# Reordering of the step schedule: bias preparation, first attention normalisation and transposes, and the clustered-FFN softmax and mask steps

A Trainium2 kernel in raw Bass, reviewed for correctness before it was run.

## The reference

~~~python
import numpy as np
import jax
import jax.numpy as jnp
def _softmax(x, axis=-1):
    return jax.nn.softmax(x, axis=axis)
def _gelu(x):
    return jax.nn.gelu(x, approximate=True)
def _silu(x):
    return jax.nn.silu(x)
def _sigmoid(x):
    return jax.nn.sigmoid(x)
def _layernorm(x, axis=-1, eps=1e-05):
    m = jnp.mean(x, axis=axis, keepdims=True)
    v = jnp.var(x, axis=axis, keepdims=True)
    return (x - m) / jnp.sqrt(v + eps)
def _scatter_add(tgt, idx, src, axis=0):
    return tgt.at[idx].add(src)
def _segment_sum(src, seg, n):
    return jax.ops.segment_sum(src, seg, n)
kernel_name = 'mk_hybrid_d1_jaxref_r8_364c13'
def setup_inputs(seed: int=0):
    np.random.seed(seed)
    _w = jnp.asarray
    def _L0_attn_a_setup():
        import math
        import jax, jax.numpy as jnp
        import numpy as np
        IN_F, OUT_F, HID = (512, 512, 512)
        WINDOW, STRIPES = (6, 3)
        def make_sparse_mask(n_in=IN_F, n_out=OUT_F, window=WINDOW, stripes=STRIPES):
            m = np.zeros((n_in, n_out), dtype=np.float32)
            stride = int(math.sqrt(n_in))
            for k in range(stripes):
                ps = stride * k
                for i in range(0, n_in, window):
                    m[ps + i:ps + i + window, i:i + window] = 1.0
            mb = m.astype(bool)
            return jnp.asarray((mb | mb.T).astype(np.float32))
        key = jax.random.key(seed)
        k1, k2, k3, k4 = jax.random.split(key, 4)
        scale = 1.0 / math.sqrt(IN_F)
        x = jax.random.normal(k1, (8, 96, IN_F), dtype=jnp.float32)
        w1 = jax.random.normal(k2, (HID, IN_F), dtype=jnp.float32) * scale
        w2 = jax.random.normal(k3, (OUT_F, HID), dtype=jnp.float32) * scale
        b2 = jax.random.normal(k4, (OUT_F,), dtype=jnp.float32) * scale
        return {'x': x, 'w1': w1, 'w2': w2, 'b2': b2, 'sparse_mask': make_sparse_mask()}
    _L0_attn_a_in = _L0_attn_a_setup()
    def _L0_attn_b_setup():
        import jax, jax.numpy as jnp
        import numpy as np
        H = 512
        D = H // 4
        key = jax.random.key(seed)
        k1, k2, k3, k4, k5 = jax.random.split(key, 5)
        x = jax.random.normal(k1, (4, 512, H), dtype=jnp.float32)
        s_in = 1.0 / np.sqrt(H)
        Wqkv = jax.random.normal(k2, (H, 3 * D), dtype=jnp.float32) * s_in
        bqkv = jax.random.normal(k3, (3 * D,), dtype=jnp.float32) * 0.01
        Wo = jax.random.normal(k4, (D, H), dtype=jnp.float32) * (1.0 / np.sqrt(D))
        bo = jax.random.normal(k5, (H,), dtype=jnp.float32) * 0.01
        return {'x': x, 'Wqkv': Wqkv, 'bqkv': bqkv, 'Wo': Wo, 'bo': bo}
    _L0_attn_b_in = _L0_attn_b_setup()
    def _L0_ffn_setup():
        import jax, jax.numpy as jnp
        import numpy as np
        IN_F = 512
        OUT_F = 512
        N_CLUSTERS = 64
        THRESHOLD = 0.01
        TEMPERATURE = 0.1
        BATCH, SEQ = (4, 256)
        key = jax.random.key(seed)
        k1, k2, k3, k4, k5 = jax.random.split(key, 5)
        s = 1.0 / np.sqrt(IN_F)
        return {'input': jax.random.normal(k1, (BATCH, SEQ, IN_F), dtype=jnp.float32), 'weight': jax.random.normal(k2, (OUT_F, IN_F), dtype=jnp.float32) * s, 'bias': jax.random.uniform(k3, (OUT_F,), dtype=jnp.float32, minval=-s, maxval=s), 'centroids': jax.random.normal(k4, (N_CLUSTERS, IN_F), dtype=jnp.float32) * s, 'assignments': jax.random.randint(k5, (OUT_F,), 0, N_CLUSTERS, dtype=jnp.int32)}
    _L0_ffn_in = _L0_ffn_setup()
    _d = {'L0_attn_a_x': _L0_attn_a_in['x'], 'L0_attn_a_w1': _L0_attn_a_in['w1'], 'L0_attn_a_w2': _L0_attn_a_in['w2'], 'L0_attn_a_b2': _L0_attn_a_in['b2'], 'L0_attn_a_sparse_mask': _L0_attn_a_in['sparse_mask'], 'L0_attn_b_Wqkv': _L0_attn_b_in['Wqkv'], 'L0_attn_b_bqkv': _L0_attn_b_in['bqkv'], 'L0_attn_b_Wo': _L0_attn_b_in['Wo'], 'L0_attn_b_bo': _L0_attn_b_in['bo'], 'L0_ffn_weight': _L0_ffn_in['weight'], 'L0_ffn_bias': _L0_ffn_in['bias'], 'L0_ffn_centroids': _L0_ffn_in['centroids'], 'L0_ffn_assignments': _L0_ffn_in['assignments']}
    _x0 = _d['L0_attn_a_x']
    _d['L0_attn_a_x'] = jax.random.normal(jax.random.fold_in(jax.random.key(seed), 1), (4, 512, 512), dtype=_x0.dtype)
    del _x0
    return _d
def reference(L0_attn_a_x, L0_attn_a_w1, L0_attn_a_w2, L0_attn_a_b2, L0_attn_a_sparse_mask, L0_attn_b_Wqkv, L0_attn_b_bqkv, L0_attn_b_Wo, L0_attn_b_bo, L0_ffn_weight, L0_ffn_bias, L0_ffn_centroids, L0_ffn_assignments):
    def _L0_attn_a_ref(x, w1, w2, b2, sparse_mask):
        import math
        import jax, jax.numpy as jnp
        import numpy as np
        IN_F, OUT_F, HID = (512, 512, 512)
        WINDOW, STRIPES = (6, 3)
        def make_sparse_mask(n_in=IN_F, n_out=OUT_F, window=WINDOW, stripes=STRIPES):
            m = np.zeros((n_in, n_out), dtype=np.float32)
            stride = int(math.sqrt(n_in))
            for k in range(stripes):
                ps = stride * k
                for i in range(0, n_in, window):
                    m[ps + i:ps + i + window, i:i + window] = 1.0
            mb = m.astype(bool)
            return jnp.asarray((mb | mb.T).astype(np.float32))
        attn = jnp.einsum('ds,td->st', w1, w2) * sparse_mask
        y = jnp.einsum('bds,st->bdt', x, attn) + b2
        return jax.nn.gelu(y, approximate=False)
    def _L0_attn_b_ref(x, Wqkv, bqkv, Wo, bo):
        import jax, jax.numpy as jnp
        import numpy as np
        H = 512
        D = H // 4
        B, S, C = x.shape
        d = C // 4
        qkv = jnp.einsum('bsc,cf->bsf', x, Wqkv) + bqkv
        qkv = qkv.reshape(B, S, 3, d)
        q, k, v = (qkv[:, :, 0], qkv[:, :, 1], qkv[:, :, 2])
        scale = 1.0 / jnp.sqrt(jnp.float32(d)).astype(x.dtype)
        attn = jnp.einsum('bqd,bkd->bqk', q, k) * scale
        attn = jax.nn.softmax(attn, axis=-1)
        out = jnp.einsum('bqk,bkd->bqd', attn, v)
        return jnp.einsum('bqd,dc->bqc', out, Wo) + bo
    def _L0_ffn_ref(input, weight, bias, centroids, assignments):
        import jax, jax.numpy as jnp
        import numpy as np
        IN_F = 512
        OUT_F = 512
        N_CLUSTERS = 64
        THRESHOLD = 0.01
        TEMPERATURE = 0.1
        BATCH, SEQ = (4, 256)
        shape = input.shape
        x = input.reshape(-1, shape[-1])
        dots = jax.nn.softmax(x @ centroids.T / TEMPERATURE, axis=-1)
        hits = dots > THRESHOLD
        query_sel = jnp.any(hits, axis=1)
        cluster_sel = jnp.any(hits, axis=0)
        row_sel = cluster_sel[assignments]
        dense = x @ weight.T + bias
        out = jnp.where(query_sel[:, None] & row_sel[None, :], dense, jnp.zeros((), dense.dtype))
        return out.reshape(*shape[:-1], -1)
    x = L0_attn_a_x
    x = x + _L0_attn_a_ref(_layernorm(x, axis=-1), L0_attn_a_w1, L0_attn_a_w2, L0_attn_a_b2, L0_attn_a_sparse_mask)
    x = x + _L0_ffn_ref(_layernorm(x, axis=-1), L0_ffn_weight, L0_ffn_bias, L0_ffn_centroids, L0_ffn_assignments)
    x = x + _L0_attn_b_ref(_layernorm(x, axis=-1), L0_attn_b_Wqkv, L0_attn_b_bqkv, L0_attn_b_Wo, L0_attn_b_bo)
    x = x + _L0_ffn_ref(_layernorm(x, axis=-1), L0_ffn_weight, L0_ffn_bias, L0_ffn_centroids, L0_ffn_assignments)
    return x
_drawn_inputs = setup_inputs
def setup_inputs(seed=0):
    import zlib
    import numpy as np
    out = dict(_drawn_inputs(seed))
    spreads = {}
    factors = {'L0_attn_b_bqkv': 8.0, 'L0_attn_b_bo': 8.0}
    for name, (base, spread) in spreads.items():
        noise = np.random.default_rng([zlib.crc32(name.encode()), seed]).standard_normal(out[name].shape)
        drawn = base * np.exp(spread * noise) if base else spread * noise
        out[name] = jnp.asarray(drawn.astype(out[name].dtype))
    for name, factor in factors.items():
        out[name] = (out[name] * factor).astype(out[name].dtype)
    return out
~~~

## The kernel before

This version passed the check below.

Parts that the change does not touch are left out, as marked.

~~~python
from contextlib import ExitStack
import concourse.bass as bass
from concourse import mybir
F32 = mybir.dt.float32
F32R = mybir.dt.float32r
I32 = mybir.dt.int32
ALU = mybir.AluOpType
ACT = mybir.ActivationFunctionType
AX = mybir.AxisListType
P = 128
NB, S, D = 4, 512, 512
TPB = S // P
NT = NB * TPB
KC = D // P
DH = D // 4
NC = 64
EPS = 1e-5
THRESHOLD = 0.01
INV_TEMPERATURE = 10.0
SCALE = float(DH) ** -0.5
T_BANKS = 4
M_BANKS = 4
FREED_BY_VECTOR = ("attn", "q", "k", "pv", "wo")
def schedule():
    o = []
    def step(*s):
        o.append(s)
    def transposed(what, b, t):
        step("T", what, b, t)
        step("lo", what, b, t)
    def residual(what, stage, b, t):
        step(what, "", b, t)
        step("stats", stage, b, t)
    for c in range(KC):
        step("T", "w2", 0, c)
        step("w1", "", 0, c)
        step("lo", "w2", 0, c)
    for t in range(TPB):
        step("M", "attn", 0, t)
        step("mask_attn", "", 0, t)
        if t:
            step("split_attn", "", 0, t - 1)
            step("norm", 1, 0, t - 1)
        step("stats", 1, 0, t)
    step("T", "x1", 0, 0)
    step("split_attn", "", 0, TPB - 1)
    step("norm", 1, 0, TPB - 1)
    step("lo", "x1", 0, 0)
    for t in range(1, TPB):
        transposed("x1", 0, t)
    step("onehot", "", 0, 0)
    for t in range(TPB):
        step("T", "ffn", 0, t)
        if t >= 2:
            step("T", "x1", 1, t - 2)
        step("M", "y1", 0, t)
        if t:
            residual("x1", 2, 0, t - 1)
        step("lo", "ffn", 0, t)
        if t >= 2:
            step("lo", "x1", 1, t - 2)
        step("stats", 1, 1, t)
        if t:
            step("norm", 1, 1, t - 1)
            if t >= 2:
                step("norm", 2, 0, t - 2)
    transposed("cen", 0, 0)
    for b in range(1, NB):
        for t in range(TPB):
            jobs = []
            if b == 1 and t < 2:
                jobs.append(("x1", 1, t + 2))
            if b == 1 or t + 1 < TPB:
                jobs.append(("x2", b - 1, t + (b > 1)))
            for job in jobs:
                step("T", *job)
            step("M", "y1", b, t)
            if t:
                residual("x1", 2, b, t - 1)
            elif b == 1:
                residual("x1", 2, 0, TPB - 1)
            for job in jobs:
                step("lo", *job)
            if b == 1 and t == 0:
                step("norm", 1, 1, TPB - 1)
                step("norm", 2, 0, TPB - 2)
            elif b == 1 and t == 1:
                step("norm", 2, 0, TPB - 1)
            elif t >= 2:
                step("norm", 2, b, t - 2)
            if b + 1 < NB:
                step("stats", 1, b + 1, t)
                if t:
                    step("norm", 1, b + 1, t - 1)
        step("M", "cl2", b - 1, 0)
        residual("x1", 2, b, TPB - 1)
        step("norm", 2, b, TPB - 2)
        if b + 1 < NB:
            step("norm", 1, b + 1, TPB - 1)
            for t in range(TPB):
                step("T", "x1", b + 1, t)
                if t == TPB - 1:
                    step("T", "x2", b, 0)
                step("M", "dn2", b - 1, t)
                if t == 0:
                    step("norm", 2, b, TPB - 1)
                step("lo", "x1", b + 1, t)
                if t == TPB - 1:
                    step("lo", "x2", b, 0)
                if t == 0:
                    step("T", "tc2", b - 1, 0)
                    step("logit2", "", b - 1, 0)
                if t == 2:
                    step("prob2", "", b - 1, 0)
    clustered(step, transposed, 2)
    for t in range(TPB):
        step("masked", "x2", 0, t)
    for t in range(TPB):
        residual("x2", 3, 0, t)
        if t:
            step("norm", 3, 0, t - 1)
            transposed("x3", 0, t - 1)
    step("norm", 3, 0, TPB - 1)
    transposed("x3", 0, TPB - 1)
    for b in range(NB):
        step("M", "q", b, 0)
        if b:
            residual("x3", 4, b - 1, TPB - 1)
            step("norm", 4, b - 1, TPB - 2)
            transposed("x4", b - 1, 0)
        step("M", "k", b, 0)
        step("lo_q", "", b, 0)
        if b:
            step("norm", 4, b - 1, TPB - 1)
            transposed("x4", b - 1, 1)
        step("M", "v", b, 0)
        step("lo_k", "", b, 0)
        if b + 1 < NB:
            for t in range(TPB):
                step("bias_o", "", b, t)
                step("masked", "x2", b + 1, t)
        else:
            for t in range(TPB):
# ... lines 144 to 154 left out
        if b + 1 < NB:
            residual("x2", 3, b + 1, 0)
        for t in range(TPB):
            step("T", "p", b, t)
            if b + 1 < NB and t >= 2:
                step("T", "x3", b + 1, t - 2)
            if b and (b < NB - 1 or t < 1) and t < TPB - 1:
                step("M", "dn4", b - 1, t)
            step("lo", "p", b, t)
            if b + 1 < NB:
                if t >= 2:
                    step("lo", "x3", b + 1, t - 2)
                step("norm", 3, b + 1, t)
                if t + 1 < TPB:
                    residual("x2", 3, b + 1, t + 1)
            if b and t == 0:
                step("T", "tc4", b - 1, 0)
            if b and t == 0:
                step("logit4", "", b - 1, 0)
            if b and t == 2:
                step("prob4", "", b - 1, 0)
        step("M", "pv", b, 0)
        if b + 1 < NB:
            step("T", "x3", b + 1, TPB - 2)
            if b:
                step("M", "dn4", b - 1, TPB - 1)
            step("lo", "x3", b + 1, TPB - 2)
        step("lo_o", "", b, 0)
        if b + 1 < NB:
            step("T", "x3", b + 1, TPB - 1)
        for t in range(TPB):
            step("M", "wo", b, t)
        if b + 1 < NB:
            step("lo", "x3", b + 1, TPB - 1)
        for t in range(TPB - 1):
            residual("x3", 4, b, t)
            if t:
                step("norm", 4, b, t - 1)
    step("M", "dn4", NB - 2, 1)
    residual("x3", 4, NB - 1, TPB - 1)
    step("norm", 4, NB - 1, TPB - 2)
    clustered(step, transposed, 4)
    outs = [divmod(n if n < NT - 2 * TPB else n + TPB if n < NT - TPB else n - TPB, TPB) for n in range(NT)]
    for out in outs:
        step("masked", "out", *out)
        step("out", "", *out)
    return o
def clustered(step, transposed, stage):
    b, what = NB - 1, f"x{stage}"
    dense, clusters = f"dn{stage}", f"cl{stage}"
    for t in range(TPB):
        if t < 2 and stage == 2:
            step("M", dense, b - 1, t)
        if t == 0:
            step("norm", stage, b, TPB - 1)
        transposed(what, b, t)
        if stage == 2 and t == 0:
            step("T", "tc2", b - 1, 0)
            step("logit2", "", b - 1, 0)
        if stage == 2 and t == 1:
            step("prob2", "", b - 1, 0)
    step("M", clusters, b, 0)
    step("M", dense, b, 0)
    step("T", f"tc{stage}", b, 0)
    step(f"logit{stage}", "", b, 0)
    step("M", dense, b, 1)
    step(f"prob{stage}", "", b, 0)
    step("M", dense, b, 2)
    step(f"best{stage}", "", 0, 0)
    step("M", dense, b, 3)
    step(f"mask{stage}", "", 0, 0)
    step("M", dense, b - 1, 2)
    step("M", dense, b - 1, 3)
def masked_by_vector(kind, b, t):
    return b * TPB + t < TPB and t % 2 == 0 if kind == "x2" else t % TPB == 2
def program(nc, x_d, w1_d, w2_d, b2_d, sparse_d, wqkv_d, bqkv_d, wo_d, bo_d, ffn_d, fb_d, cen_d,
            assign_d, out_d):
    STEPS = schedule()
    T_AT = {}
    M_AT = {}
    for s in STEPS:
        if s[0] == "T":
            T_AT[s[1:]] = len(T_AT)
        if s[0] in ("best2", "best4"):
            T_AT[s[0], 0, 0] = len(T_AT)
        if s[0] in ("mask2", "mask4"):
            M_AT[s[0], 0, 0] = len(M_AT)
        if s[0] == "M":
            M_AT[s[1:]] = len(M_AT)
    M_JOBS = list(M_AT)
    STAT_AT = {s[1:]: n for n, s in enumerate([s for s in STEPS if s[0] == "stats"])}
    MASK_AT = {s[1:]: n for n, s in enumerate([s for s in STEPS if s[0] == "masked" and not masked_by_vector(*s[1:])])}
    BIAS_AT = {s[2:]: n for n, s in enumerate([s for s in STEPS if s[0] == "bias_o"])}
    NORM_AT = {s[1:]: n for n, s in enumerate([s for s in STEPS if s[0] == "norm"])}
    HI_JOBS = [j for j in T_AT if j[0] not in ("tc2", "tc4", "best2", "best4")]
    HI_AT = {j: n for n, j in enumerate(HI_JOBS)}
    SOFT = [(s[0][-1], s[2]) for s in STEPS if s[0] in ("logit2", "logit4")]
    assert list(T_AT.values()) == [T_AT[j] for j in [
        (s[1:] if s[0] == "lo" else ("tc" + s[0][-1], s[2], 0) if s[0] in ("logit2", "logit4") else (s[0], 0, 0))
        for s in STEPS if s[0] in ("lo", "logit2", "logit4", "best2", "best4")]]
    ctx = ExitStack()
    with ctx:
        def sb(name, shape, dt=F32):
            return ctx.enter_context(nc.sbuf_tensor(name, shape, dt))
        def sem(name):
            return ctx.enter_context(nc.semaphore(name))
# ... lines 261 to 332 left out
        t_bank = [ctx.enter_context(nc.psum_tensor(f"t_bank{i}", [P, 512], F32)) for i in range(T_BANKS)]
        m_bank = [ctx.enter_context(nc.psum_tensor(f"m_bank{i}", [P, 512], F32)) for i in range(M_BANKS)]
# ... lines 335 to 400 left out
        def _(sp):
            rows_of = lambda d: d.rearrange("(c p) n -> p c n", p=P)
            def load_x(b):
                sp.dma_start(x_tok[:, b * TPB:(b + 1) * TPB, :], rows_of(x_d[b])).then_inc(ld[f"x{b}"], 16)
            sp.dma_start(w2_raw[:, :, :], rows_of(w2_d)).then_inc(ld["w2"], 16)
            sp.dma_start(w1_raw[:, :, :], rows_of(w1_d)).then_inc(ld["w1"], 16)
            load_x(0)
            sp.dma_start(sparse, rows_of(sparse_d)).then_inc(ld["sparse"], 16)
            sp.dma_start(cen_raw, cen_d).then_inc(ld["cen"], 16)
            sp.wait_ge(t_done, T_AT["w2", 0, KC - 1] + 1)
            sp.dma_start(ffn_raw[:, :, :], rows_of(ffn_d)).then_inc(ld["ffn"], 16)
            load_x(1)
            sp.wait_ge(attn_split, KC)
            sp.dma_start(wo_raw, wo_d).then_inc(ld["wo"], 16)
            sp.dma_start(wqkv_raw, rows_of(wqkv_d)).then_inc(ld["wqkv"], 16)
            load_x(2)
            load_x(3)
            outs = [b * TPB + t for kind, _, b, t in STEPS if kind == "out"]
            for at, n in enumerate(outs):
                sp.wait_ge(out_done, at + 1)
                sp.dma_start(out_d[n // TPB, (n % TPB) * P:(n % TPB + 1) * P, :], x_tok[:, n, :]).then_inc(stored, 16)
            sp.wait_ge(stored, 16 * NT)
        @block.gpsimd
        def _(pool):
            pchained = [0]
            def link(ins):
                pchained[0] += 1
                ins.then_inc(pchain, 1)
                pool.wait_ge(pchain, pchained[0])
            pool.memset(ident[:, :], 0.0).then_inc(pchain, 1)
            pchained[0] += 1
            pool.wait_ge(pchain, 1)
            pool.affine_select(out=ident[:, :], in_=ident[:, :], compare_op=ALU.not_equal, fill=1.0,
                               base=0, pattern=[[-1, P]], channel_multiplier=1).then_inc(consts, 1)
            pool.memset(half[:, :], -0.5).then_inc(consts, 1)
            pool.memset(f32(ones[:, :]), 1.0).then_inc(consts, 1)
            pool.memset(f32(bias1[:, :]), 0.0).then_inc(consts, 1)
            pool.memset(f32(bias2[:, :]), 0.0).then_inc(consts, 1)
            pool.memset(f32(csel[:, :]), 0.0).then_inc(consts, 1)
            pool.memset(best[:, :, :], 0.0).then_inc(consts, 1)
            pool.iota(cluster[:, :], pattern=[[0, 1]], base=0, channel_multiplier=1,
                      allow_small_or_imprecise_dtypes=True).then_inc(consts, 1)
            pool.wait_ge(ld["small"], 96)
            pool.wait_ge(consts, 8)
            for j, bias in enumerate((bias1, bias2)):
                link(pool.tensor_copy(bias[32:33, :], bias_raw[32:33, j, :]))
                link(pool.tensor_copy(bias[0:1, :], bias_raw[0:1, j, :]))
                pool.tensor_tensor(bias[32:33, :], bias_raw[32:33, j, :], f32(bias[32:33, :]),
                                   ALU.subtract).then_inc(bias_split, 1)
                pool.wait_ge(bias_split, j + 1)
            pieces = [("hi", c) for c in range(KC + 1)] + [("lo", c) for c in range(KC + 1)]
            def split_late(part, c):
                if (part, c) == ("hi", 0):
                    pool.wait_ge(ld["wqkv"], 16)
                    pool.wait_ge(ld["wo"], 16)
                if (part, c) == ("lo", 0):
                    pool.wait_ge(late_split, KC + 1)
                raw = wo_raw if c == KC else wqkv_raw[:, c, :]
                hi = wo_hi[:, :] if c == KC else wqkv_hi[:, c, :]
                lo = wo_lo[:, :] if c == KC else wqkv_lo[:, c, :]
                if part == "hi":
                    pool.tensor_copy(hi, raw).then_inc(late_split, 1)
                else:
                    pool.tensor_tensor(lo, raw, f32(hi), ALU.subtract).then_inc(late_split, 1)
            for kind, what, b, t in STEPS:
                n = b * TPB + t
                if kind == "stats":
                    at = STAT_AT[what, b, t]
                    i = (what - 1) * NT + n
                    pool.wait_ge(stats_done, at + 1)
                    link(pool.tensor_scalar(ve[:, i:i + 1], mv[:, i, 1:2], EPS, None, ALU.add))
                    link(pool.tensor_tensor(rstd[:, i:i + 1], ve[:, i:i + 1], half[:, :], ALU.pow))
                    pool.tensor_scalar(nbias[:, i:i + 1], mv[:, i, 0:1], rstd[:, i:i + 1], -1.0, ALU.mult,
                                       ALU.mult).then_inc(rstd_done, 1)
                    if (what == 2 and b >= 1 or what == 1 and b >= 2) and pieces:
                        split_late(*pieces.pop(0))
                elif kind == "masked" and (what, b, t) in MASK_AT:
                    last = "mask2" if what == "x2" else "mask4"
                    pool.wait_ge(*m_freed(M_AT[last, 0, 0]))
                    pool.wait_ge(*m_freed(M_AT["dn2" if what == "x2" else "dn4", b, t]))
                    pool.tensor_tensor(y_tok[:, n, :], y_tok[:, n, :], rows[:, :], ALU.mult).then_inc(y_masked, 1)
                elif kind == "bias_o":
                    pool.wait_ge(norm_done, NORM_AT[3, b, t] + 1)
                    if n == 0:
                        pool.wait_ge(ld["bias"], 16)
                    pool.tensor_tensor(x_tok[:, n, :], x_tok[:, n, :], bo[:, :], ALU.add).then_inc(bo_added, 1)
        @block.scalar
        def _(act):
            act.dma_start(bias_raw[0:1, 0, :], b2_d.rearrange("(a n) -> a n", a=1)).then_inc(ld["small"], 16)
            act.dma_start(bias_raw[32:33, 0, :], b2_d.rearrange("(a n) -> a n", a=1)).then_inc(ld["small"], 16)
            act.dma_start(bias_raw[0:1, 1, :], fb_d.rearrange("(a n) -> a n", a=1)).then_inc(ld["small"], 16)
            act.dma_start(bias_raw[32:33, 1, :], fb_d.rearrange("(a n) -> a n", a=1)).then_inc(ld["small"], 16)
            act.dma_start(bqkv[:, :], bqkv_d.rearrange("(j p) -> p j", p=P),
                          allow_slow_non_contiguous=True).then_inc(ld["small"], 16)
            act.dma_start(assign, assign_d.rearrange("(a n) -> a n", a=1).broadcast_to([P, D])).then_inc(ld["small"], 16)
            act.dma_start(bo[:, :], bo_d.rearrange("(a n) -> a n", a=1).broadcast_to([P, D])).then_inc(ld["bias"], 16)
            for kind, what, b, t in STEPS:
                n = b * TPB + t
                if kind == "w1":
                    if t == 0:
                        act.wait_ge(ld["w1"], 16)
                    act.activation(w1_hi[:, t, :], w1_raw[:, t, :], ACT.Copy).then_inc(w1_hi_done, 1)
                elif kind == "norm":
                    i = (what - 1) * NT + n
                    dst = (xn_odd, xn_even)[(what - 1) % 2]
# ... lines 506 to 508 left out
                    elif what >= 3:
                        act.wait_ge(t_done, T_AT[f"x{what - 2}", NB - 1, t] + 1)
                    act.activation(dst[:, t, :], x_tok[:, n, :], ACT.Identity, bias=nbias[:, i:i + 1],
                                   scale=rstd[:, i:i + 1]).then_inc(norm_done, 1)
                elif kind == "T" and (what, b, t) in HI_AT:
                    j = T_AT[what, b, t]
                    act.wait_ge(t_done, j + 1)
                    if what == "x1" and b >= 1:
                        act.wait_ge(m_done, M_AT["y1", b - 1, t] + 1)
                    elif what == "x2" and b == NB - 1:
                        act.wait_ge(m_done, M_AT["y1", b, t] + 1)
                    elif what == "x2":
                        act.wait_ge(m_done, (M_AT["dn2", b - 1, t] if b else M_AT["attn", 0, KC - 1]) + 1)
                    elif what == "x3":
                        act.wait_ge(m_done, (M_AT["v", b - 1, 0] if b else M_AT["dn2", NB - 1, t]) + 1)
                    elif what == "x4" and b == NB - 1:
                        act.wait_ge(m_done, M_AT["v", b, 0] + 1)
                    elif what == "x4":
                        act.wait_ge(m_done, (M_AT["dn4", b - 1, t] if b else M_AT["dn2", NB - 2, t]) + 1)
                    elif what in ("p", "v") and b >= 1:
                        act.wait_ge(m_done, M_AT["pv", b - 1, 0] + 1)
                    elif what in ("p", "v"):
# ... lines 531 to 535 left out
                elif kind == "M" and what != "attn" and what != "wo":
# ... lines 537 to 559 left out
                    elif what in ("q", "k"):
# ... lines 561 to 563 left out
                        if b == 0 and what == "q":
                            act.wait_ge(ld["small"], 96)
                        act.activation((q_hi, k_hi)[j], bank[:, :], ACT.Identity,
                                       bias=bqkv[:, j:j + 1]).then_inc(m_hi, 1)
                    elif what == "v":
                        if b:
                            act.wait_ge(t_done, T_AT["v", b - 1, 0] + 1)
                        else:
                            act.wait_ge(late_split, 2 * KC + 2)
                        act.activation(vt[:, :], bank[:, :], ACT.Identity, bias=bqkv[:, 2:3]).then_inc(m_act, 1)
                    elif what == "pv":
                        if b:
# ... lines 576 to 587 left out
                elif kind in ("mask2", "mask4"):
                    m = M_AT[kind, 0, 0]
                    act.wait_ge(m_done, m + 1)
                    if kind == "mask4":
                        act.wait_ge(y_masked, sum(s[0] == "x2" for s in MASK_AT))
                        act.wait_ge(x2_done, NT)
                    act.activation(rows[:, :], m_bank[m % M_BANKS][:, :], ACT.Copy).then_inc(m_act, 1)
        @block.vector
        def _(dve):
            chained = [0]
            def link(ins):
                chained[0] += 1
                ins.then_inc(chain, 1)
                dve.wait_ge(chain, chained[0])
            for kind, what, b, t in STEPS:
                n = b * TPB + t
                if kind == "lo":
                    j = T_AT[what, b, t]
                    hi, lo = split_of(what, b, t)
                    dve.wait_ge(t_hi, HI_AT[what, b, t] + 1)
                    dve.tensor_tensor(lo, bank_view(what, t_bank[j % T_BANKS]), f32(hi), ALU.subtract).then_inc(t_free, 1)
                elif kind == "stats":
                    i = (what - 1) * NT + n
                    at = STAT_AT[what, b, t]
                    if what == 1:
                        dve.wait_ge(ld[f"x{b}"], 16)
                    elif what == 4:
                        dve.wait_ge(*m_freed(M_AT["wo", b, t]))
# ... lines 616 to 619 left out
                elif kind == "w1":
                    dve.wait_ge(w1_hi_done, t + 1)
                    dve.tensor_tensor(w1_lo[:, t, :], w1_raw[:, t, :], f32(w1_hi[:, t, :]),
                                      ALU.subtract).then_inc(w1_split, 1)
                elif kind == "mask_attn":
                    m = M_AT["attn", 0, t]
                    if t == 0:
                        dve.wait_ge(ld["sparse"], 16)
                    dve.wait_ge(m_done, m + 1)
                    dve.tensor_tensor(attn_f[:, t, :], m_bank[m % M_BANKS][:, :], sparse[:, t, :],
                                      ALU.mult).then_inc(m_dve, 1)
                elif kind == "split_attn":
                    dve.wait_ge(attn_hi_done, t + 1)
                    dve.tensor_tensor(attn_lo[:, t, :], attn_f[:, t, :], f32(attn_hi[:, t, :]),
                                      ALU.subtract).then_inc(attn_split, 1)
                elif kind == "onehot":
                    dve.wait_ge(consts, 8)
                    dve.wait_ge(ld["small"], 96)
                    dve.tensor_scalar(onehot[:, :], assign, cluster[:, 0:1], None, ALU.is_equal)\
                       .then_inc(onehot_done, 1)
# ... lines 640 to 653 left out
                elif kind in ("lo_q", "lo_k"):
# ... lines 655 to 658 left out
                    dve.scalar_tensor_tensor(out=lo, in0=m_bank[m % M_BANKS][:, :], scalar=bqkv[:, c:c + 1],
                                             in1=f32(hi), op0=ALU.add, op1=ALU.subtract).then_inc(m_dve, 1)
                elif kind == "lo_o":
                    m = M_AT["pv", b, 0]
                    dve.wait_ge(m_hi, 3 * b + 3)
                    dve.tensor_tensor(o_lo, m_bank[m % M_BANKS][:, :], f32(o_hi), ALU.subtract).then_inc(m_dve, 1)
                elif kind == "exp":
                    m = M_AT["sc", b, t]
# ... lines 667 to 669 left out
                elif kind == "x3":
                    m = M_AT["wo", b, t]
                    dve.wait_ge(*m_freed(M_AT["sc", b, t]))
                    link(dve.reciprocal(rden[:, n:n + 1], den[:, n:n + 1]))
                    dve.wait_ge(m_done, m + 1)
                    dve.wait_ge(bo_added, BIAS_AT[b, t] + 1)
# ... lines 676 to 678 left out
                elif kind in ("logit2", "logit4"):
# ... lines 680 to 686 left out
                    dve.wait_ge(t_free, tc + 1)
                    link(dve.tensor_reduce(out=cmx[:, :], in_=cl[:, :, :], op=ALU.max, axis=AX.X))
                    dve.tensor_tensor(cl[:, :, :], cl[:, :, :], cmx[:, :].unsqueeze(2).broadcast_to([P, TPB, NC]),
                                      ALU.subtract).then_inc(c_shift, 1)
                elif kind in ("prob2", "prob4"):
                    at = SOFT.index((kind[-1], b))
                    late = kind == "prob4"
                    dve.wait_ge(c_exp, at + 1)
                    link(dve.tensor_reduce(out=csum[:, :], in_=ce[:, :, :], op=ALU.add, axis=AX.X))
                    link(dve.reciprocal(crec[:, :], csum[:, :]))
                    link(dve.tensor_tensor(cl[:, :, :], ce[:, :, :], crec[:, :].unsqueeze(2).broadcast_to([P, TPB, NC]),
                                           ALU.mult))
                    link(dve.tensor_reduce(out=cmx[:, :], in_=cl[:, :, :], op=ALU.max, axis=AX.X))
                    dve.tensor_scalar(qsel[:, int(late), b * TPB:(b + 1) * TPB], cmx[:, :], THRESHOLD, None, ALU.is_gt)
                    if late and b == 0:
                        link(dve.tensor_copy(best[:, :, :], cl[:, :, :]))
                    else:
                        link(dve.tensor_tensor(best[:, :, :], best[:, :, :], cl[:, :, :], ALU.max))
                elif kind in ("best2", "best4"):
                    tm = T_AT[kind, 0, 0]
                    dve.tensor_reduce(out=best1[:, :], in_=best[:, :, :].rearrange("p t c -> p c t"), op=ALU.max,
                                      axis=AX.X).then_inc(best_done, 1)
                    dve.wait_ge(t_done, tm + 1)
                    dve.tensor_reduce(out=csel1[:, :], in_=t_bank[tm % T_BANKS][0:NC, 0:P], op=ALU.max,
                                      axis=AX.X).then_inc(t_free, 1)
                    dve.wait_ge(t_free, tm + 1)
                    dve.tensor_scalar(csel[0:NC, :], csel1[:, :].broadcast_to([NC, P]), THRESHOLD, None,
                                      ALU.is_gt).then_inc(csel_done, 1)
        @block.tensor
        def _(pe):
            pe.wait_ge(consts, 8)
            def products(bank, pairs, bias=None, first=True, last=True):
                count = 3 * len(pairs) + (bias is not None)
                n = 0
                for (a_hi, a_lo), (w_hi, w_lo) in pairs:
                    for a, w in ((a_hi, w_hi), (a_lo, w_hi), (a_hi, w_lo)):
                        ins = pe.matmul(bank[:, :], a, w, start=(first and n == 0), stop=(last and n == count - 1))
                        n += 1
                if bias is not None:
                    ins = pe.matmul(bank[:, :], ones[:, :], bias[:, :], start=False, stop=True)
                return ins
            def t_free_for(j):
                if j >= T_BANKS:
                    pe.wait_ge(t_free, j - T_BANKS + 1)
                return t_bank[j % T_BANKS]
            def m_free_for(m):
                if m >= M_BANKS:
                    pe.wait_ge(*m_freed(m - M_BANKS))
                return m_bank[m % M_BANKS]
            def split_ready(what, b, t):
                pe.wait_ge(t_free, T_AT[what, b, t] + 1)
            for kind, what, b, t in STEPS:
                n = b * TPB + t
                if kind == "T":
                    j = T_AT[what, b, t]
                    bank = t_free_for(j)
                    if what in ("x1", "x2", "x3", "x4"):
                        stage = int(what[1])
                        src = (xn_odd, xn_even)[(stage - 1) % 2][:, t, :]
                        pe.wait_ge(norm_done, NORM_AT[stage, b, t] + 1)
                        blocks = [src[:, c * P:(c + 1) * P] for c in range(KC)]
                    elif what in ("w2", "ffn"):
                        raw = w2_raw if what == "w2" else ffn_raw
                        if t == 0:
                            pe.wait_ge(ld[what], 16)
                        blocks = [raw[:, c, t * P:(t + 1) * P] for c in range(KC)]
                    elif what == "cen":
                        pe.wait_ge(ld["cen"], 16)
                        blocks = [cen_raw[:, c * P:(c + 1) * P] for c in range(KC)]
                    elif what == "v":
                        pe.wait_ge(*m_freed(M_AT["v", b, 0]))
                        blocks = [vt[:, c * P:(c + 1) * P] for c in range(KC)]
                    elif what == "p":
                        pe.wait_ge(*m_freed(M_AT["sc", b, t]))
                        blocks = [p_tok[:, t, c * P:(c + 1) * P] for c in range(KC)]
                    else:
                        pe.wait_ge(*m_freed(M_AT["cl" + what[-1], b, 0]))
                        blocks = [lg[:, c * P:(c + 1) * P] for c in range(TPB)]
                    for c, blk in enumerate(blocks):
                        r = blk.shape[0]
                        ins = pe.transpose(bank[:, c * r:(c + 1) * r], blk, ident[0:r, 0:r])
                    ins.then_inc(t_done, 1)
                elif kind == "M":
                    m = M_AT[what, b, t]
                    bank = m_free_for(m)
                    cols = slice(t * P, (t + 1) * P)
                    if what == "attn":
                        for c in range(KC):
                            if t == 0:
                                pe.wait_ge(w1_split, c + 1)
                                split_ready("w2", 0, c)
                            ins = products(bank, [((w1_hi[:, c, cols], w1_lo[:, c, cols]),
                                                   (w2t_hi[:, c, :], w2t_lo[:, c, :]))], first=c == 0, last=c == KC - 1)
                    elif what == "y1":
                        if b == 0 and t == 0:
                            pe.wait_ge(attn_split, KC)
                            pe.wait_ge(bias_split, 2)
                        split_ready("x1", b, t)
                        ins = products(bank, [((odd_hi[:, c, cols], odd_lo[:, c, cols]),
                                               (attn_hi[:, c, :], attn_lo[:, c, :])) for c in range(KC)], bias1)
                    elif what in ("cl2", "cl4"):
                        if what == "cl2" and b == 0:
                            split_ready("cen", 0, 0)
                        split_ready("x" + what[-1], b, TPB - 1)
                        for c in range(KC):
                            for h, a in enumerate(clustered_in(b)):
                                ins = pe.matmul(bank[:, :], cen_hl[:, c, :], a[:, c, :],
                                                start=(c + h == 0), stop=(c == KC - 1 and h == 1))
                    elif what in ("dn2", "dn4"):
                        if what == "dn2" and n == 0:
                            split_ready("ffn", 0, KC - 1)
                        hi, lo = clustered_in(b)
                        ins = products(bank, [((hi[:, c, cols], lo[:, c, cols]),
                                               (ffn_hi[:, c, :], ffn_lo[:, c, :])) for c in range(KC)], bias2)
                    elif what in ("q", "k", "v"):
                        w = slice("qkv".index(what) * DH, ("qkv".index(what) + 1) * DH)
                        if b == 0 and what == "q":
                            pe.wait_ge(late_split, 2 * KC + 2)
                        if what == "q":
                            split_ready("x3", b, TPB - 1)
                        ins = products(bank, [((wqkv_hi[:, c, w], wqkv_lo[:, c, w]),
                                               (odd_hi[:, c, :], odd_lo[:, c, :])) for c in range(KC)])
                    elif what == "sc":
                        if t == 0:
                            pe.wait_ge(*m_freed(M_AT["k", b, 0]))
                        ins = products(bank, [((q_hi[:, cols], q_lo[:, cols]), (k_hi, k_lo))])
                    elif what == "pv":
# ... lines 814 to 817 left out
                    elif what == "wo":
                        if t == 0:
                            pe.wait_ge(*m_freed(M_AT["pv", b, 0]))
                        ins = products(bank, [((o_hi[:, cols], o_lo[:, cols]), (wo_hi[:, :], wo_lo[:, :]))])
                    ins.then_inc(m_done, 1)
                elif kind in ("best2", "best4"):
                    j = T_AT[kind, 0, 0]
                    bank = t_free_for(j)
                    pe.wait_ge(best_done, 1 + (kind == "best4"))
                    pe.transpose(bank[0:NC, 0:P], best1[:, :], ident[:, :]).then_inc(t_done, 1)
                elif kind in ("mask2", "mask4"):
                    m = M_AT[kind, 0, 0]
                    bank = m_free_for(m)
                    pe.wait_ge(csel_done, 1 + (kind == "mask4"))
                    pe.wait_ge(onehot_done, 1)
                    pe.matmul(bank[:, :], csel[:, :], onehot[:, :], start=True, stop=True).then_inc(m_done, 1)
_INS = ["L0_attn_a_x", "L0_attn_a_w1", "L0_attn_a_w2", "L0_attn_a_b2", "L0_attn_a_sparse_mask", "L0_attn_b_Wqkv",
        "L0_attn_b_bqkv", "L0_attn_b_Wo", "L0_attn_b_bo", "L0_ffn_weight", "L0_ffn_bias", "L0_ffn_centroids",
        "L0_ffn_assignments"]
def kernel(**inputs):
# ... lines 838 to 842 left out
    for name in _INS:
        a = np.ascontiguousarray(inputs[name])
        arrays[f"in_{name}"] = a
        args.append(nc.dram_tensor(f"in_{name}", a.shape, mybir.dt.from_np(a.dtype), kind="ExternalInput").ap())
    out = nc.dram_tensor("out", (NB, S, D), F32, kind="ExternalOutput").ap()
# ... lines 848 to 851 left out
~~~

## The change

The change shortens stalls by reordering work in the common step list that all engines follow. Bias splitting on the pool engine becomes a scheduled step after the first row statistics, and the tensor engine waits for it only where a bias row is added. The first batch's second residual, normalisation and transposes are pipelined with masking. Cluster probabilities move behind more urgent vector work, and the cluster transpose, best and mask steps move ahead of some dense products.

~~~diff
--- before.py
+++ after.py
@@ -41,8 +41,9 @@
         if t:
             step("split_attn", "", 0, t - 1)
             step("norm", 1, 0, t - 1)
         step("stats", 1, 0, t)
+    step("biases", "", 0, 0)
     step("T", "x1", 0, 0)
     step("split_attn", "", 0, TPB - 1)
     step("norm", 1, 0, TPB - 1)
     step("lo", "x1", 0, 0)
@@ -114,15 +115,23 @@
                     step("prob2", "", b - 1, 0)
     clustered(step, transposed, 2)
     for t in range(TPB):
         step("masked", "x2", 0, t)
-    for t in range(TPB):
-        residual("x2", 3, 0, t)
         if t:
-            step("norm", 3, 0, t - 1)
-            transposed("x3", 0, t - 1)
+            residual("x2", 3, 0, t - 1)
+        if t >= 2:
+            step("norm", 3, 0, t - 2)
+            step("T", "x3", 0, t - 2)
+        if t >= 3:
+            step("lo", "x3", 0, t - 3)
+    residual("x2", 3, 0, TPB - 1)
+    step("norm", 3, 0, TPB - 2)
+    step("T", "x3", 0, TPB - 2)
     step("norm", 3, 0, TPB - 1)
-    transposed("x3", 0, TPB - 1)
+    step("lo", "x3", 0, TPB - 3)
+    step("T", "x3", 0, TPB - 1)
+    step("lo", "x3", 0, TPB - 2)
+    step("lo", "x3", 0, TPB - 1)
     for b in range(NB):
         step("M", "q", b, 0)
         if b:
             residual("x3", 4, b - 1, TPB - 1)
@@ -170,10 +179,8 @@
             if b and t == 0:
                 step("T", "tc4", b - 1, 0)
             if b and t == 0:
                 step("logit4", "", b - 1, 0)
-            if b and t == 2:
-                step("prob4", "", b - 1, 0)
         step("M", "pv", b, 0)
         if b + 1 < NB:
             step("T", "x3", b + 1, TPB - 2)
             if b:
@@ -181,8 +188,10 @@
             step("lo", "x3", b + 1, TPB - 2)
         step("lo_o", "", b, 0)
         if b + 1 < NB:
             step("T", "x3", b + 1, TPB - 1)
+        if b:
+            step("prob4", "", b - 1, 0)
         for t in range(TPB):
             step("M", "wo", b, t)
         if b + 1 < NB:
             step("lo", "x3", b + 1, TPB - 1)
@@ -210,20 +219,20 @@
         transposed(what, b, t)
         if stage == 2 and t == 0:
             step("T", "tc2", b - 1, 0)
             step("logit2", "", b - 1, 0)
-        if stage == 2 and t == 1:
-            step("prob2", "", b - 1, 0)
+    if stage == 2:
+        step("prob2", "", b - 1, 0)
     step("M", clusters, b, 0)
+    step("T", f"tc{stage}", b, 0)
     step("M", dense, b, 0)
-    step("T", f"tc{stage}", b, 0)
     step(f"logit{stage}", "", b, 0)
     step("M", dense, b, 1)
     step(f"prob{stage}", "", b, 0)
+    step(f"best{stage}", "", 0, 0)
     step("M", dense, b, 2)
-    step(f"best{stage}", "", 0, 0)
+    step(f"mask{stage}", "", 0, 0)
     step("M", dense, b, 3)
-    step(f"mask{stage}", "", 0, 0)
     step("M", dense, b - 1, 2)
     step("M", dense, b - 1, 3)
 def masked_by_vector(kind, b, t):
     return b * TPB + t < TPB and t % 2 == 0 if kind == "x2" else t % TPB == 2
@@ -439,16 +448,8 @@
             pool.memset(f32(csel[:, :]), 0.0).then_inc(consts, 1)
             pool.memset(best[:, :, :], 0.0).then_inc(consts, 1)
             pool.iota(cluster[:, :], pattern=[[0, 1]], base=0, channel_multiplier=1,
                       allow_small_or_imprecise_dtypes=True).then_inc(consts, 1)
-            pool.wait_ge(ld["small"], 96)
-            pool.wait_ge(consts, 8)
-            for j, bias in enumerate((bias1, bias2)):
-                link(pool.tensor_copy(bias[32:33, :], bias_raw[32:33, j, :]))
-                link(pool.tensor_copy(bias[0:1, :], bias_raw[0:1, j, :]))
-                pool.tensor_tensor(bias[32:33, :], bias_raw[32:33, j, :], f32(bias[32:33, :]),
-                                   ALU.subtract).then_inc(bias_split, 1)
-                pool.wait_ge(bias_split, j + 1)
             pieces = [("hi", c) for c in range(KC + 1)] + [("lo", c) for c in range(KC + 1)]
             def split_late(part, c):
                 if (part, c) == ("hi", 0):
                     pool.wait_ge(ld["wqkv"], 16)
@@ -473,8 +474,17 @@
                     pool.tensor_scalar(nbias[:, i:i + 1], mv[:, i, 0:1], rstd[:, i:i + 1], -1.0, ALU.mult,
                                        ALU.mult).then_inc(rstd_done, 1)
                     if (what == 2 and b >= 1 or what == 1 and b >= 2) and pieces:
                         split_late(*pieces.pop(0))
+                elif kind == "biases":
+                    pool.wait_ge(ld["small"], 96)
+                    pool.wait_ge(consts, 8)
+                    for j, bias in enumerate((bias1, bias2)):
+                        link(pool.tensor_copy(bias[32:33, :], bias_raw[32:33, j, :]))
+                        link(pool.tensor_copy(bias[0:1, :], bias_raw[0:1, j, :]))
+                        pool.tensor_tensor(bias[32:33, :], bias_raw[32:33, j, :], f32(bias[32:33, :]),
+                                           ALU.subtract).then_inc(bias_split, 1)
+                        pool.wait_ge(bias_split, j + 1)
                 elif kind == "masked" and (what, b, t) in MASK_AT:
                     last = "mask2" if what == "x2" else "mask4"
                     pool.wait_ge(*m_freed(M_AT[last, 0, 0]))
                     pool.wait_ge(*m_freed(M_AT["dn2" if what == "x2" else "dn4", b, t]))
@@ -722,8 +732,9 @@
                     for a, w in ((a_hi, w_hi), (a_lo, w_hi), (a_hi, w_lo)):
                         ins = pe.matmul(bank[:, :], a, w, start=(first and n == 0), stop=(last and n == count - 1))
                         n += 1
                 if bias is not None:
+                    pe.wait_ge(bias_split, 2)
                     ins = pe.matmul(bank[:, :], ones[:, :], bias[:, :], start=False, stop=True)
                 return ins
             def t_free_for(j):
                 if j >= T_BANKS:
@@ -779,9 +790,8 @@
                                                    (w2t_hi[:, c, :], w2t_lo[:, c, :]))], first=c == 0, last=c == KC - 1)
                     elif what == "y1":
                         if b == 0 and t == 0:
                             pe.wait_ge(attn_split, KC)
-                            pe.wait_ge(bias_split, 2)
                         split_ready("x1", b, t)
                         ins = products(bank, [((odd_hi[:, c, cols], odd_lo[:, c, cols]),
                                                (attn_hi[:, c, :], attn_lo[:, c, :])) for c in range(KC)], bias1)
                     elif what in ("cl2", "cl4"):
~~~

## The check

The check is the build for the chip, then a run in the instruction-level simulator with its race detector on. The run must end, and the outputs must be finite and agree with the reference within bounds. The ways it can end:

A. it passes
B. a data race: two accesses to the same memory (SBUF, PSUM or DRAM) that nothing orders, a PSUM bank conflict among them
C. a semaphore race: a wait that different increments can meet, or an increment or clear that is not ordered with a wait and can change what the wait sees
D. deadlock or hang: instructions wait on each other for ever, whether the build finds the cycle, the simulator stops, or the run times out
E. NaN or inf turns up in an output or on the way
F. wrong values: finite, but they differ from the reference by more than the check allows
G. a read of memory that was never written or still holds another tile's data, or an access out of bounds
H. the build refuses the kernel: no space, an operand or instruction that the hardware rules do not allow, or a check of the builder such as low-precision accumulation
I. the chip stops the program with an error

## The review, before the run

**Transpose banks.** The build asserts that T order equals the order of "lo", "logit" and "best".
- The new x3 sequence is T0, T1, lo0, T2, lo1, T3, lo2, lo3. Both orders are 0,1,2,3.
- In `clustered`, T order is x2(3,0), tc2(2), x2(3,1..3), tc2(3), best2, and the freeing steps run in the same order.
- T x3(0,2) reuses the bank of tc2(3), and T x3(0,3) that of best2. Both are freed before.

**Matrix banks.** Numbering from cl2(3)=c gives dn2(3,0..2)=c+1..c+3, mask2=c+4, dn2(3,3)=c+5. `M_AT` comes from the same list that PE and Act walk, so m_done and Act's evacuations should move together. The body of `m_freed` is not shown, but it is called with a job index. mask2 needs cl2(3) freed, and Act evacuates that earlier. `masked` waits for both the mask and its own dn2 tile, so it does not rely on dn2(3,3) preceding mask2.

**Deadlock.**
- PE now stops at tc2(3) right after cl2(3). Act needs only that matmul and earlier transposes to free it.
- PE stops at best2 after dn2(3,1). DVE needs c_exp, and Act needs c_shift plus evacuations of matmuls already issued. mask2 then waits for csel_done, which follows the best2 transpose.
- In the x2 section Pool runs masked1, stats0, stats1, masked3, stats2, stats3. DVE runs x2(1) after masked1 and x2(3) after masked3, so there is no cycle.
- prob4 now sits after lo_o. `wo` waits for pv to be freed by lo_o and for its bank's former job to be freed, not for prob4.

**Softmax scratch.** `cl`, `ce`, `cmx` and `csum` are single buffers. Every logit is still followed by its own prob before the next logit: logit2(2), prob2(2), logit2(3), and logit4(b-1), prob4(b-1), logit4(b). `SOFT.index` therefore still matches c_exp. prob4(0) still resets `best` after best2 has read it.

**Reuse of odd_hi/odd_lo.** Act waits for dn2(3,t) in m_done before writing x3(0,t), and DVE's lo waits for t_hi. PE issues all dn2 before T x3(0,0). Safe.

**Bias rows.** Pool waits for 96 on ld["small"] and 8 on consts, links each copy, and posts bias_split twice. `products` waits for 2 before the bias matmul of every y1, dn2 and dn4. Waiting inside an open accumulation group is harmless, because the start flag and bank do not change. The first y1 comes after the "biases" step.

**Least trusted place: `half`.** `pool.wait_ge(consts, 8)` used to run before any stats step. Now stats(1,0,0..3) run first, and `pow` reads `half` with no consts wait.
- The preceding `link(pool.tensor_scalar(ve...` makes Pool wait for a later instruction of its own queue. pchain goes 1 for the ident memset, then 2 for that instruction.
- Each Q7 core works in order and an instruction completes only when all eight have, so the memset has finished by then. Each core also reads the partitions it wrote itself, so the cross-core hazard in the Trainium skill's "GPSIMD Engine Reference" does not apply.
- The passing version already relies on such cover on DVE: `qsel` is written with no increment, ordered only by the following linked `best` operation.

**Other readers of consts.** PE waits for 8 at its start and DVE at onehot, so `ident`, `ones`, `csel`, `best` and `cluster` stay ordered.

**Unseen.** `bias_raw` now lives past norm(1,0,0..2). If it were a view of `xn_odd`, this would break, but nothing shown suggests that. Vector masking directly precedes x2(0). The "out" path already places a vector mask right before its consumer, so it is presumably linked.

**Numerics.** Operations and operand order within each product do not change.

Chances: A 86%, B 5%, C 1%, D 3%, E 0.5%, F 1.5%, G 1%, H 1.5%, I 0.5%.

Forecast: A

## The result

The version failed with a data race.

~~~text
RaceCondition: Serialization hazard (Pool instruction with Q7 core 2 reading SBUF partitions 32-47 then Pool instruction with Q7 core 0 reading SBUF partitions 32-47): the earlier instruction is Pool instruction #26 and engine Pool is only synchronized with Pool instructions through #25 when the current instruction issues; two Q7 cores both reading, or both writing, the same 16 SBUF partitions at the same time can corrupt data and hang the Pool engine (seen on trn2 hardware). Make the Pool engine wait for the earlier instruction's completion before it issues the current one.
Earlier instruction:
I-135 :  PL TensorScalarPtr wait:S[pchain]>=9 out=[dt.float32@nbias_set+3:[[64, 128], [1, 1]]] in=[dt.float32@mv_set+6:[[128, 128], [1, 1]], dt.float32@rstd_set+3:[[64, 128], [1, 1]], -1] op0=AluOpType.mult reverse0=False op1=AluOpType.mult reverse1=False apply_transpose=False is_tensor_scalar_addr=False is_scalar_tensor_tensor=False is_tensor_tensor_scan=False negate_second_output=False  update:S[rstd_done]++1
Current instruction:
I-138 :  PL TensorCopy wait:S[consts]>=8 out=[dt.float32r@bias1_set+16384:[[512, 1], [1, 512]]] in=[dt.float32@y_tok_set+262144:[[8192, 1], [1, 512]]]  update:S[pchain]++1
~~~

## The repair

A later version passed the same check. Against the failing version:

~~~diff
--- before.py
+++ after.py
@@ -472,18 +472,19 @@
                     link(pool.tensor_scalar(ve[:, i:i + 1], mv[:, i, 1:2], EPS, None, ALU.add))
                     link(pool.tensor_tensor(rstd[:, i:i + 1], ve[:, i:i + 1], half[:, :], ALU.pow))
                     pool.tensor_scalar(nbias[:, i:i + 1], mv[:, i, 0:1], rstd[:, i:i + 1], -1.0, ALU.mult,
                                        ALU.mult).then_inc(rstd_done, 1)
                     if (what == 2 and b >= 1 or what == 1 and b >= 2) and pieces:
                         split_late(*pieces.pop(0))
                 elif kind == "biases":
                     pool.wait_ge(ld["small"], 96)
                     pool.wait_ge(consts, 8)
+                    pool.wait_ge(rstd_done, TPB)
                     for j, bias in enumerate((bias1, bias2)):
                         link(pool.tensor_copy(bias[32:33, :], bias_raw[32:33, j, :]))
                         link(pool.tensor_copy(bias[0:1, :], bias_raw[0:1, j, :]))
                         pool.tensor_tensor(bias[32:33, :], bias_raw[32:33, j, :], f32(bias[32:33, :]),
                                            ALU.subtract).then_inc(bias_split, 1)
                         pool.wait_ge(bias_split, j + 1)
                 elif kind == "masked" and (what, b, t) in MASK_AT:
                     last = "mask2" if what == "x2" else "mask4"
                     pool.wait_ge(*m_freed(M_AT[last, 0, 0]))
~~~

## Why

**The fault.** The change moves the bias split on Pool from before the step loop into a step, `step("biases", "", 0, 0)`, placed after the four `step("stats", 1, 0, t)` steps. The block keeps its old entry waits, `pool.wait_ge(ld["small"], 96)` and `pool.wait_ge(consts, 8)`, and these no longer cover the Pool instruction just in front of it.

In the old place they did. The eight setup instructions after the `ident` memset each post `consts`, and the memset is waited for through `pchain`. So `wait_ge(consts, 8)` meant that everything Pool had issued was complete.

In the new place the instruction in front is the last one of a stats step: `pool.tensor_scalar(nbias[:, i:i + 1], ...)` with `.then_inc(rstd_done, 1)`. It is not linked, and Pool does not wait for it.

**The message.** The earlier instruction writes `nbias_set+3`. With `i = (what - 1) * NT + n`, that is stage 1, batch 0, t = 3. Its wait `S[pchain]>=9` agrees: one for the memset plus two links in each of four stats steps. That wait covers Pool up to the `pow`, which fits "through #25", and leaves #26, the `nbias` instruction itself, uncovered.

The current instruction writes `bias1_set+16384` with a row of 512, so partition 32. It reads `y_tok_set+262144` with a row of 8192, also partition 32. It is the block's first instruction, `pool.tensor_copy(bias[32:33, :], bias_raw[32:33, j, :])` at j = 0. Its wait is `S[consts]>=8`, long since met.

The `nbias` instruction spans 128 partitions, so core 2 reads partitions 32-47. By the message, core 0 does the one-row copy at partition 32. The Trainium skill's "GPSIMD Engine Reference" says a core starts the next instruction once its own share is done, while other cores may still be busy. It also places core k on partitions 16k to 16k+15 of every instruction, so that core 0 serves partition 32 here rests on the message alone. On the message's account, core 0 can therefore read partitions 32-47 while core 2 is still reading them.

The two instructions share no data: one reads `mv` and `rstd`, the other `bias_raw`. The hazard that the message names is two cores at the same 16 partitions, both reading.

This does not arise between stats steps. Their instructions all start at partition 0 and span the same partitions, so each core stays on its own sixteen.

**The repair.** `pool.wait_ge(rstd_done, TPB)` is the whole repair. In the code shown only the `nbias` instructions post `rstd_done`, one per stats step, and exactly four come before `biases`. The value 4 therefore needs the t = 3 instruction, and an instruction completes only when all eight cores have finished. Pool now has nothing in flight when the copy issues. This is real ordering, so it cures the fault and does not merely quiet the check.

The number is tied to the place. If `biases` stood after more stats steps, 4 could be met while a later `nbias` was still running.

**What has nothing to do with it.** The repaired version passed with the rest of the change in place: the pipelined x3 steps, the moved `prob`, `best` and `mask` steps, and `pe.wait_ge(bias_split, 2)` inside `products`. It also still reads `half` in `pow` with no new wait.

**Not settled.** The message does not show whether the two reads overlapped in time in that run, or only that nothing ordered them. How its instruction numbers are counted is not shown either.

## On a chip

By the tool's own message, two Q7 cores reading the same 16 partitions at once can corrupt data and hang the Pool engine, and it says this was seen on trn2 hardware; this kernel was not run on a chip. The skill's "GPSIMD Engine Reference" supports the missing barrier between consecutive Pool instructions, but what it reports as measured is stale reads of another core's writes, so the harm from two reads rests on the message alone.

## The review in hindsight

The miss is in the bias paragraph: "Pool waits for 96 on ld["small"] and 8 on consts, links each copy, and posts bias_split twice." This checks that the block's data is ready and that its consumer waits. It assumes that entering the block right after a stats step is as safe as entering it after setup.

The review did raise the Q7 cores, and dismissed the hazard for `half`: "Each core also reads the partitions it wrote itself". That holds for `half` and the stats instructions, which start at partition 0. The same question was not put to the moved instructions, which cover one row each, at partition 32 or 0, and the first of which starts at partition 32.

The code hinted at the rule. The link after the copy to `bias[0:1, :]` orders nothing that the following subtract on row 32 needs, though it also keeps that copy ahead of the `bias_split` post that the tensor engine waits for. The clearer sign is `pool.wait_ge(bias_split, j + 1)`, which stands also after the last trip, where nothing left in the block needs it. A fence with no data dependence behind it suggests that Pool must be idle between these one-row instructions and their neighbours. Asking which wait covers the last `nbias` before the block finds none.

The reading of `half` as safe agrees with the repaired version, which passed without a wait for it. B was given 5%.

## What to carry to other kernels

When Pool instructions are moved, look at the Pool instruction that now stands in front of them and find the wait that covers its completion; a wait that fenced the old place may be met long before the new one. When the fence is a counter posted once per step, count the steps before the new place, because the number is right only while that count holds.
